# Deeper rings in the expert stage, and the last adds and last layer norm shared out among GpSimd, VectorE and ScalarE

A Trainium2 kernel in raw Bass, reviewed for correctness before it was run.

## The reference

~~~python
import numpy as np
import jax
import jax.numpy as jnp
def _softmax(x, axis=-1):
    return jax.nn.softmax(x, axis=axis)
def _gelu(x):
    return jax.nn.gelu(x, approximate=True)
def _silu(x):
    return jax.nn.silu(x)
def _sigmoid(x):
    return jax.nn.sigmoid(x)
def _layernorm(x, axis=-1, eps=1e-05):
    m = jnp.mean(x, axis=axis, keepdims=True)
    v = jnp.var(x, axis=axis, keepdims=True)
    return (x - m) / jnp.sqrt(v + eps)
def _scatter_add(tgt, idx, src, axis=0):
    return tgt.at[idx].add(src)
def _segment_sum(src, seg, n):
    return jax.ops.segment_sum(src, seg, n)
kernel_name = 'mk_seq_postln_d1_jaxref_r8_7190a7'
def setup_inputs(seed: int=0):
    np.random.seed(seed)
    _w = jnp.asarray
    def _L0_attn_setup():
        import jax, jax.numpy as jnp
        import numpy as np
        B, T, C, H = (2, 256, 128, 16)
        R = 32
        LORA_SCALE = 0.5
        HD = C // H
        def lora_linear(x, w, b, la, lb):
            return x @ w.T + b + LORA_SCALE * (x @ la.T @ lb.T)
        key = jax.random.key(seed)
        ks = jax.random.split(key, 8)
        std = 0.02
        return {'x': jax.random.normal(ks[0], (B, T, C), jnp.float32), 'w_attn': jax.random.normal(ks[1], (3 * C, C), jnp.float32) * std, 'b_attn': jnp.zeros((3 * C,), jnp.float32), 'la_attn': jax.random.normal(ks[2], (R, C), jnp.float32) * std, 'lb_attn': jax.random.normal(ks[3], (3 * C, R), jnp.float32) * std, 'w_proj': jax.random.normal(ks[4], (C, C), jnp.float32) * std, 'b_proj': jnp.zeros((C,), jnp.float32), 'la_proj': jax.random.normal(ks[5], (R, C), jnp.float32) * std, 'lb_proj': jax.random.normal(ks[6], (C, R), jnp.float32) * std}
    _L0_attn_in = _L0_attn_setup()
    def _L0_ffn_setup():
        import jax, jax.numpy as jnp
        import numpy as np
        NUM_EXPERTS = 8
        TOP_K = 2
        B, T, D, F = (4, 256, 128, 352)
        key = jax.random.key(seed)
        ks = jax.random.split(key, 5)
        return {'x': jax.random.normal(ks[0], (B, T, D), dtype=jnp.float32), 'router_w': jax.random.normal(ks[1], (D, NUM_EXPERTS), dtype=jnp.float32) * 0.02, 'gate_proj': jax.random.normal(ks[2], (NUM_EXPERTS, D, F), dtype=jnp.float32) * 0.02, 'up_proj': jax.random.normal(ks[3], (NUM_EXPERTS, D, F), dtype=jnp.float32) * 0.02, 'down_proj': jax.random.normal(ks[4], (NUM_EXPERTS, F, D), dtype=jnp.float32) * 0.02}
    _L0_ffn_in = _L0_ffn_setup()
    _d = {'L0_attn_x': _L0_attn_in['x'], 'L0_attn_w_attn': _L0_attn_in['w_attn'], 'L0_attn_b_attn': _L0_attn_in['b_attn'], 'L0_attn_la_attn': _L0_attn_in['la_attn'], 'L0_attn_lb_attn': _L0_attn_in['lb_attn'], 'L0_attn_w_proj': _L0_attn_in['w_proj'], 'L0_attn_b_proj': _L0_attn_in['b_proj'], 'L0_attn_la_proj': _L0_attn_in['la_proj'], 'L0_attn_lb_proj': _L0_attn_in['lb_proj'], 'L0_ffn_router_w': _L0_ffn_in['router_w'], 'L0_ffn_gate_proj': _L0_ffn_in['gate_proj'], 'L0_ffn_up_proj': _L0_ffn_in['up_proj'], 'L0_ffn_down_proj': _L0_ffn_in['down_proj']}
    _x0 = _d['L0_attn_x']
    _d['L0_attn_x'] = jax.random.normal(jax.random.fold_in(jax.random.key(seed), 1), (4, 512, 128), dtype=_x0.dtype)
    del _x0
    return _d
def reference(L0_attn_x, L0_attn_w_attn, L0_attn_b_attn, L0_attn_la_attn, L0_attn_lb_attn, L0_attn_w_proj, L0_attn_b_proj, L0_attn_la_proj, L0_attn_lb_proj, L0_ffn_router_w, L0_ffn_gate_proj, L0_ffn_up_proj, L0_ffn_down_proj):
    def _L0_attn_ref(x, w_attn, b_attn, la_attn, lb_attn, w_proj, b_proj, la_proj, lb_proj):
        import jax, jax.numpy as jnp
        import numpy as np
        B, T, C, H = (2, 256, 128, 16)
        R = 32
        LORA_SCALE = 0.5
        HD = C // H
        def lora_linear(x, w, b, la, lb):
            return x @ w.T + b + LORA_SCALE * (x @ la.T @ lb.T)
        Bsz, Tlen, Cdim = x.shape
        qkv = lora_linear(x, w_attn, b_attn, la_attn, lb_attn)
        q, k, v = jnp.split(qkv, 3, axis=2)
        rs = lambda t: t.reshape(Bsz, Tlen, H, HD).transpose(0, 2, 1, 3)
        q, k, v = (rs(q), rs(k), rs(v))
        att = jnp.einsum('bhqd,bhkd->bhqk', q, k) * (1.0 / np.sqrt(HD))
        causal = jnp.tril(jnp.ones((Tlen, Tlen), dtype=bool))
        att = jnp.where(causal[None, None], att, -jnp.inf)
        att = jax.nn.softmax(att, axis=-1)
        y = jnp.einsum('bhqk,bhkd->bhqd', att, v)
        y = y.transpose(0, 2, 1, 3).reshape(Bsz, Tlen, Cdim)
        return lora_linear(y, w_proj, b_proj, la_proj, lb_proj)
    def _L0_ffn_ref(x, router_w, gate_proj, up_proj, down_proj):
        import jax, jax.numpy as jnp
        import numpy as np
        NUM_EXPERTS = 8
        TOP_K = 2
        B, T, D, F = (4, 256, 128, 352)
        scores = jnp.einsum('btd,de->bte', x, router_w).astype(jnp.float32)
        probs = jax.nn.softmax(scores, axis=-1)
        routing_weights, routing_idx = jax.lax.top_k(probs, TOP_K)
        routing_weights = (routing_weights / jnp.sum(routing_weights, axis=-1, keepdims=True)).astype(x.dtype)
        one_hot = jax.nn.one_hot(routing_idx, NUM_EXPERTS, dtype=x.dtype)
        expert_w = jnp.einsum('btke,btk->bte', one_hot, routing_weights)
        dispatched = jnp.einsum('btd,btke->bted', x, one_hot)
        gate = jnp.einsum('bted,edf->btef', dispatched, gate_proj)
        up = jnp.einsum('bted,edf->btef', dispatched, up_proj)
        acts = jax.nn.silu(gate) * up
        expert_out = jnp.einsum('btef,efd->bted', acts, down_proj)
        return jnp.einsum('bted,bte->btd', expert_out, expert_w)
    x = L0_attn_x
    x = _layernorm(x + _L0_attn_ref(x, L0_attn_w_attn, L0_attn_b_attn, L0_attn_la_attn, L0_attn_lb_attn, L0_attn_w_proj, L0_attn_b_proj, L0_attn_la_proj, L0_attn_lb_proj), axis=-1)
    x = _layernorm(x + _L0_ffn_ref(x, L0_ffn_router_w, L0_ffn_gate_proj, L0_ffn_up_proj, L0_ffn_down_proj), axis=-1)
    return x
_drawn_inputs = setup_inputs
def setup_inputs(seed=0):
    import zlib
    import numpy as np
    out = dict(_drawn_inputs(seed))
    spreads = {'L0_attn_b_attn': (0.0, 0.398), 'L0_attn_b_proj': (0.0, 0.1)}
    factors = {'L0_attn_w_attn': 8.0,
     'L0_attn_la_attn': 8.0,
     'L0_attn_lb_attn': 8.0,
     'L0_attn_la_proj': 8.0,
     'L0_attn_lb_proj': 8.0,
     'L0_ffn_router_w': 8.0,
     'L0_ffn_gate_proj': 8.0,
     'L0_ffn_up_proj': 8.0,
     'L0_ffn_down_proj': 8.0}
    for name, (base, spread) in spreads.items():
        noise = np.random.default_rng([zlib.crc32(name.encode()), seed]).standard_normal(out[name].shape)
        drawn = base * np.exp(spread * noise) if base else spread * noise
        out[name] = jnp.asarray(drawn.astype(out[name].dtype))
    for name, factor in factors.items():
        out[name] = (out[name] * factor).astype(out[name].dtype)
    return out
~~~

## The kernel before

This version passed the check below.

Parts that the change does not touch are left out, as marked.

~~~python
from contextlib import ExitStack
import concourse.bass as bass
from concourse import mybir
ALU = mybir.AluOpType
ACT = mybir.ActivationFunctionType
F32 = mybir.dt.float32
BF16 = mybir.dt.bfloat16
I32 = mybir.dt.int32
U32 = mybir.dt.uint32
AX_X = mybir.AxisListType.X
P = 128
def causal_attention_then_top2_experts(
    nc: bass.Bass,
    x: bass.AP, w_attn: bass.AP, b_attn: bass.AP, la_attn: bass.AP, lb_attn: bass.AP,
    w_proj: bass.AP, b_proj: bass.AP, la_proj: bass.AP, lb_proj: bass.AP,
    router_w: bass.AP, gate_proj: bass.AP, up_proj: bass.AP, down_proj: bass.AP,
    out: bass.AP, parts_scratch: bass.AP, rows_scratch: bass.AP, chosen_scratch: bass.AP,
):
    B, T, C = x.shape
    H = 16
    D = C // H
    LORA_R = la_attn.shape[0]
    LORA_SCALE = 0.5
    SCALE = float(D) ** -0.5
    EPS = 1e-5
    NEG = -3.0e38
    E = router_w.shape[1]
    F = gate_proj.shape[2]
    TOKENS = B * T
    NT = TOKENS // P
    TB = T // P
    HQ = 4
    QPB = H // HQ
    G = B * QPB
    PARTS = 3
    PRODUCTS = 6
    Q_SLOTS = ((0, 3, 0), (3, 2, 1), (5, 1, 2))
    K_SLOTS = ((0, 3, None), (3, 2, None), (5, 1, None))
    HALF = P // 2
    FC = [(c, min(P, F - c)) for c in range(0, F, P)]
    NFC = len(FC)
    REGION = TOKENS + 2 * P
    MAX_TILES = TOKENS // P
    ET = (2 * TOKENS + E * (P - 1)) // P
    ROW = C + 2
    NO_ROW = 1 << 20
    ONE_ONE = 0x3F803F80
    RING = 6
    assert (T, C, D, TB, QPB) == (512, P, 8, 4, 4) and 3 * HALF // 8 == 24
    x_tiles = x.rearrange("b (t p) c -> p (b t) c", p=P)
    out_tiles = out.rearrange("b (t p) c -> p (b t) c", p=P)
    chosen = chosen_scratch.rearrange("(j t p) c -> j p t c", j=2, p=P)
    with ExitStack() as ctx:
        def sb(name, shape, dt=F32):
            return ctx.enter_context(nc.sbuf_tensor(name, shape, dt))
        def pb(name, shape, dt=F32):
            return ctx.enter_context(nc.psum_tensor(name, shape, dt))
        def sem(name):
            return ctx.enter_context(nc.semaphore(name))
        X = sb("X", [P, NT, C])
        WA = sb("WA", [P, 3, C])
        WP = sb("WP", [P, C])
        LB = sb("LB", [P, 4, LORA_R])
        LA = sb("LA", [LORA_R, 2, C])
        lbT = sb("lbT", [LORA_R, 4, P])
        WT = sb("WT", [P, 3, C])
        WPT = sb("WPT", [P, C])
        RW = sb("RW", [P, E])
# ... lines 69 to 78 left out
        PW = [(TB - kb) * P for kb in range(TB)]
        POFF = [HQ * sum(PW[:kb]) for kb in range(TB)]
# ... lines 81 to 86 left out
        EARLY = 8 * T
# ... lines 88 to 111 left out
        Y = reuse(TB, C)
        yT = reuse(T)
        XR = reuse(TB, C)
        stats = sb("stats", [P, TB, 6])
        mv2 = sb("mv2", [P, B, TB, 2])
        veps2 = sb("veps2", [P, B, TB])
        rstd2 = sb("rstd2", [P, B, TB])
        shift2 = sb("shift2", [P, B, TB])
        mv = sb("mv", [P, TB, 2])
# ... lines 121 to 156 left out
        fill_row = sb("fill_row", [P, E], I32)
        region_f = sb("region_f", [P, E])
        fill = sb("fill", [P, 2, ROW])
        free = Ks[:, :, :, :].rearrange("p g h t -> p (g h t)").bitcast(F32)
        GUW = free[:, 0:2 * E * F].rearrange("p (e w f) -> p e w f", e=E, w=2)
        DW = free[:, 2 * E * F:2 * E * F + E * NFC * C].rearrange("p (e k c) -> p e k c", e=E, k=NFC)
        taken = [0]
        def take(n):
            taken[0] += n
            return free_p[:, taken[0] - n:taken[0]]
        xg = take(RING * ROW).rearrange("p (n c) -> p n c", n=RING)
        xgT = take(2 * P).rearrange("p (n t) -> p n t", n=2)
        sg = take(2 * F).rearrange("p (n f) -> p n f", n=2)
        hid = take(2 * F).rearrange("p (n f) -> p n f", n=2)
        hT = take(2 * NFC * P).rearrange("p (n k t) -> p n k t", n=2, k=NFC)
        ys = take(3 * C).rearrange("p (n c) -> p n c", n=3)
        back = Qs[:, :, :, :].rearrange("p g c t -> p (g c t)").bitcast(F32)[:, 0:2 * B * TB * C].rearrange("p (b j t c) -> p b j t c", b=B, j=2, t=TB)
        slot = [pb(f"slot{i}", [P, 2 * T]) for i in range(3)]
        pvo = pb("pvo", [P, T])
        misc = pb("misc", [P, T])
        miscb = misc[:, :].bitcast(BF16)
        lb_loaded, w_loaded, late_loaded = sem("lb_loaded"), sem("w_loaded"), sem("late_loaded")
        x_loaded = [sem(f"x_loaded{b}") for b in range(B)]
        consts_ready, ident_ready, ident0 = sem("consts_ready"), sem("ident_ready"), sem("ident0")
        blanks_ready, blanked = sem("blanks_ready"), [sem(f"blanked{b}") for b in range(B)]
        zeroed = sem("zeroed")
        weights_full, weights_out = sem("weights_full"), sem("weights_out")
        xT_full, xT_out = sem("xT_full"), sem("xT_out")
        q_full, k_full, v_full = sem("q_full"), sem("k_full"), sem("v_full")
        q_out, k_out, v_out = sem("q_out"), sem("k_out"), sem("v_out")
        qsplit, ksplit, split_chain = sem("qsplit"), sem("ksplit"), sem("split_chain")
# ... lines 188 to 198 left out
        xb_ready, lists_ready = sem("xb_ready"), sem("lists_ready")
        fT_full, fT_out, proj_full = sem("fT_full"), sem("fT_out"), sem("proj_full")
        dchain = sem("dchain")
        stats_ready, veps_ready, rstd_ready = sem("stats_ready"), sem("veps_ready"), sem("rstd_ready")
        x1_ready, x1T_full, x1T_out, rows_copied = sem("x1_ready"), sem("x1T_full"), sem("x1T_out"), sem("rows_copied")
        router_full, hot_ready, gap_ready, egap_ready = sem("router_full"), sem("hot_ready"), sem("gap_ready"), sem("egap_ready")
        prefix_full, place_ready, numbered, scattered = sem("prefix_full"), sem("place_ready"), sem("numbered"), sem("scattered")
        fills_ready, tables_ready, filled = sem("fills_ready"), sem("tables_ready"), sem("filled")
        experts_loaded = sem("experts_loaded")
        xg_loaded = [sem(f"xg_loaded{i}") for i in range(RING)]
        xgT_full, xgT_ready = sem("xgT_full"), sem("xgT_ready")
        gate_full, gu_full, silu_done, h_ready = sem("gate_full"), sem("gu_full"), sem("silu_done"), sem("h_ready")
        hT_full, hT_ready, y_full, ys_ready = sem("hT_full"), sem("hT_ready"), sem("y_full"), sem("ys_ready")
        y_scattered = [sem(f"y_scattered{i}") for i in range(RING)]
        back_loaded = [sem(f"back_loaded{i}") for i in range(B)]
        first_added, both_added, shift_ready, norm2, out_stored = sem("first_added"), sem("both_added"), sem("shift_ready"), sem("norm2"), sem("out_stored")
        S_UNITS = [(3, 0, 2), (3, 2, 2), (2, 0, 2), (2, 2, 2), (1, 0, 4), (0, 0, 4)]
        T_UNITS = [(0, 0, 2), (0, 2, 2), (1, 0, 2), (1, 2, 2), (2, 0, 4), (3, 0, 4)]
        NU = len(S_UNITS)
        def s_view(u, n):
            qb, _, heads = S_UNITS[u]
            return slot[n][:, :].rearrange("p (h k) -> p h k", k=[128, 256, 512, 512][qb])[:, 0:heads, 0:(qb + 1) * P]
        def t_view(u, n):
            kb, _, heads = T_UNITS[u]
            return slot[n][:, :].rearrange("p (h k) -> p h k", k=[512, 512, 256, 128][kb])[:, 0:heads, 0:PW[kb]]
        def p_view(par, kb):
            return Pt[:, par, POFF[kb]:POFF[kb] + HQ * PW[kb]].rearrange("p (h q) -> p h q", h=HQ)
        def number_column(j):
            return rows[:, j, :, C:C + 1].rearrange("p t a -> p (t a)").bitcast(I32)
        W_DMAS = 3
        LATE_DMAS = 4
        STACK_DMAS = 2 * 2 * 16
        LOOP_FROM = 8
        LOOP_ENDS = LOOP_FROM + (ET - 1 - LOOP_FROM) // RING * RING
# ... lines 233 to 242 left out
        def _(sp):
# ... lines 244 to 251 left out
            for b in range(B):
                for s, split, slots in ((0, qsplit, Q_SLOTS), (1, ksplit, K_SLOTS)):
                    sp.wait_ge(split, b + 1)
                    dst = parts_scratch[b, s].rearrange("(p e) t -> p e t", e=PRODUCTS)
                    for first, n, part in slots:
                        src = parts[b][:, s, 0:n, :] if part is None else parts[b][:, s, part:part + 1, :].broadcast_to([P, n, T])
                        sp.dma_start(dst[:, first:first + n, :], src).then_inc(parts_stored[s][b], 16)
                sp.wait_ge(blanked[b], 1)
                for s in range(2):
                    sp.wait_ge(parts_stored[s][b], 16 * PARTS)
                    src = parts_scratch[b, s].rearrange("(j a r) t -> a r j t", a=2, r=D * PRODUCTS)
                    for a in range(2):
                        row = HALF * a + PARTS
                        if s == 0:
                            dst = Qs[row:row + D * PRODUCTS, QPB * b:QPB * (b + 1)].rearrange("p g c t -> p (g c) t")
                        else:
                            dst = Ks[row:row + D * PRODUCTS, QPB * b:QPB * (b + 1)].rearrange("p g (c a) t -> p a (g c) t", a=2)[:, a]
                        sp.dma_start(dst, src[a]).then_inc(stacks_loaded[b], 16)
# ... lines 270 to 283 left out
            for e in range(0, E, 2):
                at = sp.value_load(fill_row[0:1, e:e + 1], min_val=e * REGION, max_val=e * REGION + TOKENS)
                sp.dma_start(rows_scratch[bass.ds(at, 2 * P), :].rearrange("(p a) c -> p (a c)", a=2),
                             fill[:, :, :].rearrange("p a c -> p (a c)")).then_inc(filled, 16)
            sp.wait_ge(tables_ready, 1)
            sp.wait_ge(scattered, 16 + 2 * TB * B * 16)
            sp.wait_ge(filled, 16 * E)
            def load_rows(j, ring, index=None):
                at = sp.value_load(row_of[0:1, bass.ds(j, 1)], min_val=0, max_val=E * REGION - P)
                sp.dma_start(xg[:, ring, :], rows_scratch[bass.ds(at, P), :]).then_inc(xg_loaded[ring], 16)
            sp.wait_ge(pv_done, G)
            for j in range(RING):
                load_rows(j, j)
            with sp.Fori(1, ET // RING) as i:
                for r in range(RING):
                    sp.wait_ge(y_scattered[r], 16 * i)
                    load_rows(RING * i + r, r)
            for j in range(ET // RING * RING, ET):
                sp.wait_ge(y_scattered[j % RING], 16 * (j // RING))
                load_rows(j, j % RING)
            for r in range(RING):
                sp.wait_ge(y_scattered[r], 16 * len(range(r, ET, RING)))
            for b in range(B):
                for j in range(2):
                    sp.dma_start(back[:, b, j], chosen[j, :, b * TB:(b + 1) * TB, :]).then_inc(back_loaded[b], 16)
            for b in range(B):
                sp.wait_ge(norm2, b + 1)
                sp.dma_start(out_tiles[:, b * TB:(b + 1) * TB, :], X[:, b * TB:(b + 1) * TB, :]).then_inc(out_stored, 16)
            sp.wait_ge(out_stored, 16 * B)
        @block.gpsimd
        def _(pool):
            pool.dma_start(RW[:, :], router_w).then_inc(scattered, 16)
            pool.memset(identf[:, :], 0.0).then_inc(ident0, 1)
            pool.memset(maskb[:, :, :], 0.0).then_inc(ident0, 1)
            pool.wait_ge(ident0, 2)
            pool.affine_select(out=identf[:, :], in_=identf[:, :], compare_op=ALU.not_equal, fill=1.0,
                               base=0, pattern=[[-1, P]], channel_multiplier=1).then_inc(ident_ready, 1)
            pool.affine_select(out=maskb[:, :, :], in_=maskb[:, :, :], compare_op=ALU.is_ge, fill=NEG,
                               base=0, pattern=[[0, HQ], [-1, P]], channel_multiplier=1).then_inc(consts_ready, 1)
            pool.wait_ge(ident_ready, 1)
            pool.tensor_copy(identb[:, :], identf[:, :]).then_inc(consts_ready, 1)
            pool.memset(carry[:, :], 0.0)
# ... lines 326 to 340 left out
            pool.iota(lanes[:, :, :], pattern=[[0, TB], [1, E]], base=0, channel_multiplier=0,
                      allow_small_or_imprecise_dtypes=True)
            pool.iota(numbers[:, :, :], pattern=[[TOKENS, 2], [P, NT]], base=0, channel_multiplier=1)
            pool.iota(steps16[:, :, :], pattern=[[0, E], [P, MAX_TILES]], base=0, channel_multiplier=0,
                      allow_small_or_imprecise_dtypes=True)
# ... lines 346 to 358 left out
            for t in range(NT):
                last = pool.tensor_tensor(X[:, t, :], X[:, t, :], bp_rows[:, :], ALU.add)
            last.then_inc(xb_ready, 1)
            def wait_counted(semaphore, count_):
                pool.wait_ge(semaphore, count_)
                pool.sem_inc(pool_passed, 1)
            def split_max(g, par):
# ... lines 366 to 372 left out
                pool.wait_ge(mchain, 3 * g + 1)
                pool.tensor_tensor(r, m, p[0], ALU.subtract).then_inc(mchain, 1)
                wait_counted(mchain, 3 * g + 2)
                pool.tensor_copy(p[1], r).then_inc(mchain, 1)
                pool.wait_ge(mchain, 3 * g + 3)
                pool.tensor_tensor(p[2], r, p[1], ALU.subtract).then_inc(mparts_ready, 1)
            def select(g, par, kb):
                wait_counted(exp_done, NU * g + [2, 4, 5, 6][kb])
# ... lines 381 to 383 left out
            def inverse_deviation(b):
                wait_counted(stats_ready, b + 1)
                pool.tensor_scalar(veps[:, :], mv[:, :, 1], EPS, None, ALU.add).then_inc(veps_ready, 1)
                pool.wait_ge(veps_ready, b + 1)
                pool.tensor_tensor(rstd[:, :], veps[:, :], minus_half[:, :], ALU.pow).then_inc(rstd_ready, 1)
# ... lines 389 to 393 left out
            def scatter_rows(b, t):
# ... lines 395 to 398 left out
                for j in range(2):
                    pool.indirect_dma_start(rows_scratch, bass.IndirectOffsetOnAxis(place[:, j, t:t + 1], 0),
                                            rows[:, j, t, :], None).then_inc(scattered, 16)
            def step(g, k, end=None, chosen_before=None, scores=True):
                par = k % 2
                if not isinstance(g, int) or g >= 2:
                    wait_counted(pv_done, g - 1)
                pool.tensor_copy(vst[:, par].rearrange("p t h d -> p (t h d)"),
                                 V9[:, bass.ds(g, 1)].rearrange("p g t h d -> p (g t h d)")).then_inc(vst_ready, 1)
                if end is not None:
                    inverse_deviation(end)
                for kb in range(TB):
                    select(g, par, kb)
                    if kb == 1 and end is not None:
                        number_rows(end)
                    if kb == TB - 1 and scores:
                        split_max(g + 2, par)
                    if chosen_before is not None:
                        scatter_rows(chosen_before, kb)
            split_max(0, 0)
# ... lines 419 to 425 left out
                step(4 * b + 4, 2)
                step(4 * b + 5, 3, end=b)
                step(4 * b + 6, 0, chosen_before=b)
            step(G - 5, 1)
            step(G - 4, 2)
            step(G - 3, 3, end=B - 2)
            step(G - 2, 0, chosen_before=B - 2, scores=False)
            step(G - 1, 1, scores=False)
            inverse_deviation(B - 1)
            number_rows(B - 1)
            for t in range(TB):
                scatter_rows(B - 1, t)
            def scatter_results(j, ring):
                wait_counted(ys_ready, j + 1)
                pool.indirect_dma_start(chosen_scratch, bass.IndirectOffsetOnAxis(xg[:, ring, C:C + 1].bitcast(U32), 0),
                                        ys[:, ring % 3, :], None, bounds_check=2 * TOKENS - 1,
                                        oob_is_err=False).then_inc(y_scattered[ring], 16)
            with pool.Fori(0, ET // RING) as i:
                for r in range(RING):
                    scatter_results(RING * i + r, r)
            for j in range(ET // RING * RING, ET):
                scatter_results(j, j % RING)
            def last_deviation(b):
                pool.wait_ge(stats_ready, B + b + 1)
                pool.tensor_scalar(veps2[:, b], mv2[:, b, :, 1], EPS, None, ALU.add).then_inc(veps_ready, 1)
                pool.wait_ge(veps_ready, B + b + 1)
                pool.tensor_tensor(rstd2[:, b], veps2[:, b], minus_half[:, :], ALU.pow).then_inc(rstd_ready, 1)
            for b in range(B):
                pool.wait_ge(back_loaded[b], 32)
                xb = X[:, b * TB:(b + 1) * TB, :].rearrange("p t c -> p (t c)")
                pool.tensor_tensor(xb, xb, back[:, b, 0].rearrange("p t c -> p (t c)"), ALU.add).then_inc(first_added, 1)
                if b:
                    last_deviation(b - 1)
            last_deviation(B - 1)
        @block.scalar
        def _(act):
            for dst, src in ((LA[:, 1, :], la_proj), (WP[:, :], w_proj),
                             (bv_rows[:, :], b_attn[2 * C:3 * C].rearrange("(a c) -> a c", a=1).broadcast_to([P, C])),
                             (bp_rows[:, :], b_proj.rearrange("(a c) -> a c", a=1).broadcast_to([P, C]))):
                act.dma_start(dst, src).then_inc(late_loaded, 16)
            for b in range(B):
                act.wait_ge(xT_full, b + 1)
                if b >= 2:
                    act.wait_ge(v_full, b - 1)
                act.activation(xT[:, b % 2, :], misc[:, :], ACT.Copy).then_inc(xT_out, 1)
                for s, full, split, done in ((0, q_full, qsplit, q_out), (1, k_full, ksplit, k_out)):
                    act.wait_ge(full, b + 1)
                    if b == 0:
                        act.wait_ge(w_loaded, 16 * W_DMAS)
                    else:
                        act.wait_ge(split, b)
                    src = slot[2 * (b % 2)][:, s * T:(s + 1) * T]
                    act.activation(parts[b][:, s, 0, :], src, ACT.Identity, bias=bqk[:, s:s + 1]).then_inc(done, 1)
                    act.activation(qk[:, s, :], src, ACT.Identity, bias=bqk[:, s:s + 1]).then_inc(done, 1)
            def copy_mT(g, par):
                act.wait_ge(mT_full, g + 1)
                act.activation(mT[:, par, :], miscb[0:HQ * PARTS, 0:T], ACT.Copy).then_inc(mT_copied, 1)
                if isinstance(g, int) and g < 2:
                    act.wait_ge(mT_copied, g + 1)
# ... lines 485 to 487 left out
            def copy_pv(g):
                act.wait_ge(pv_done, g + 1)
                if not isinstance(g, int) or g >= 1:
                    act.wait_ge(yT_full, g)
                act.activation(pvs[:, :], pvo[:, :], ACT.Copy).then_inc(pvs_copied, 1)
            def copy_yT(b):
                act.wait_ge(fT_full, b + 1)
                act.activation(yT[:, :], misc[:, :], ACT.Copy).then_inc(fT_out, 1)
            def copy_x1(b):
                act.wait_ge(x1T_full, b + 1)
                act.activation(x1T[:, :], misc[:, :], ACT.Copy).then_inc(x1T_out, 1)
                act.activation(rows[:, 1, :, 0:C], rows[:, 0, :, 0:C], ACT.Copy).then_inc(rows_copied, 1)
                act.activation(X[:, bass.ds(b * TB, TB), :], rows[:, 0, :, 0:C], ACT.Copy).then_inc(rows_copied, 1)
            def exp_gap(b):
                act.wait_ge(gap_ready, b + 1)
                act.activation(egap[:, :], gap[:, :], ACT.Exp).then_inc(egap_ready, 1)
            def step(g, k, end=None, exps=True, pv=True, maxrows=True):
                par = k % 2
                for u in range(NU):
                    if exps:
# ... lines 508 to 511 left out
                        act.activation(p_view(par, kb)[:, h0:h0 + heads, :], t_view(u, (2 * u + 1) % 3), ACT.Exp,
                                       scale=SCALE).then_inc(exp_done, 1)
                    if u == 1 and maxrows:
                        copy_mT(g + 1, 1 - par)
                    if u == 2 and pv:
                        copy_pv(g - 1)
                    if u == 3 and end is not None and k == 3:
                        copy_x1(end)
                    if u == 4 and end is not None and k == 2:
                        copy_yT(end)
                    if u == 5 and end is not None and k == 3:
                        exp_gap(end)
            copy_mT(0, 0)
# ... lines 525 to 538 left out
            copy_x1(B - 1)
            exp_gap(B - 1)
            act.wait_ge(fills_ready, 1)
            for e in range(1, E, 2):
                at = act.value_load(fill_row[0:1, e:e + 1], min_val=e * REGION, max_val=e * REGION + TOKENS)
                act.dma_start(rows_scratch[bass.ds(at, 2 * P), :].rearrange("(p a) c -> p (a c)", a=2),
                              fill[:, :, :].rearrange("p a c -> p (a c)")).then_inc(filled, 16)
            def silu(s, two):
                act.wait_ge(gate_full, s + 1)
                if not isinstance(s, int) or s >= 2:
                    act.wait_ge(h_ready, s - 1)
                act.activation(sg[:, two, :], slot[two][:, 0:F], ACT.Silu).then_inc(silu_done, 1)
            def weigh(j, ring, freed):
                act.wait_ge(y_full, j + 1)
                if freed is not None:
                    act.wait_ge(y_scattered[(ring - 3) % RING], freed)
                act.activation(ys[:, ring % 3, :], pvo[:, 0:C], ACT.Copy, scale=xg[:, ring, C + 1:C + 2]).then_inc(ys_ready, 1)
            def expert_step(s, m, i=None):
                if not isinstance(s, int) or s < ET:
                    silu(s, m % 2)
                if not isinstance(s, int) or s >= 2:
                    j = s - 2
                    ring = (m - 2) % RING
                    if isinstance(s, int):
                        freed = 16 * ((j - 3) // RING + 1) if j >= 3 else None
                    else:
                        freed = 16 * ((j - 3 - (ring - 3) % RING) // RING + 1)
                    weigh(j, ring, freed)
            expert_steps(act, expert_step)
            for b in range(B):
                act.wait_ge(shift_ready, b + 1)
                for t in range(TB):
                    tile = X[:, b * TB + t, :]
                    last = act.activation(tile, tile, ACT.Identity, bias=shift2[:, b, t:t + 1], scale=rstd2[:, b, t:t + 1])
                last.then_inc(norm2, 1)
        @block.vector
        def _(dve):
            chain = [0]
            def link(instruction, carried=False):
                instruction.then_inc(dchain, 1)
                chain[0] += 1
                if loop[0] is None:
                    dve.wait_ge(dchain, chain[0])
                else:
                    dve.wait_ge(dchain, loop[0] * LINKS + chain[0])
                    if carried:
                        dve.sem_inc(dve_passed, 1)
            loop = [None]
            LINKS = 12
            dve.memset(blank_k[:, :, :].rearrange("p a t -> p (a t)").bitcast(F32), 0.0)
# ... lines 589 to 600 left out
            blank(0)
            dve.memset(pvo[:, :], 0.0)
            dve.memset(V9[:, :, :, :, D:D + 1], 1.0)
            dve.wait_ge(weights_full, 1)
            dve.tensor_scalar(lbT[:, :, :].rearrange("r j p -> r (j p)"), slot[1][0:LORA_R, 0:T], LORA_SCALE, None,
                              ALU.mult).then_inc(weights_out, 1)
            dve.wait_ge(weights_full, 2)
            dve.tensor_copy(WT[:, :, :].rearrange("p j c -> p (j c)"), slot[2][:, 0:3 * C]).then_inc(weights_out, 1)
            blank(1)
            for b in range(B):
                for s, ready, split in ((0, q_out, qsplit), (1, k_out, ksplit)):
                    high, mid, low = (parts[b][:, s, e, :] for e in range(PARTS))
                    dve.wait_ge(ready, 2 * (b + 1))
                    dve.tensor_tensor(rest[:, s, :], qk[:, s, :], high, ALU.subtract).then_inc(split_chain, 1)
                    dve.wait_ge(split_chain, 4 * b + 2 * s + 1)
                    dve.tensor_copy(mid, rest[:, s, :]).then_inc(split_chain, 1)
                    dve.wait_ge(split_chain, 4 * b + 2 * s + 2)
                    dve.tensor_tensor(low, rest[:, s, :], mid, ALU.subtract).then_inc(split, 1)
                dve.wait_ge(v_full, b + 1)
                if b == 0:
# ... lines 621 to 636 left out
            def normalize(g, i):
# ... lines 638 to 641 left out
                dve.tensor_tensor(Y[:, :, i * HQ * D:(i + 1) * HQ * D].rearrange("p t (h d) -> p t h d", h=HQ), v[:, :, :, 0:D],
                                  rl[:, :, :].rearrange("p t (h a) -> p t h a", a=1).broadcast_to([P, TB, HQ, D]),
                                  ALU.mult).then_inc(y_done, 1)
            def statistics(src, mean_variance):
                for t in range(TB):
# ... lines 647 to 663 left out
            def choose(b):
# ... lines 665 to 669 left out
                for t in range(TB):
                    last = dve.max_index(topi[:, t, :], top[:, t, :], sc[:, t, :])
                dve.tensor_tensor(gap[:, :], top[:, :, 1], top[:, :, 0], ALU.subtract).then_inc(gap_ready, 1)
                link(last)
                link(dve.tensor_copy(topf[:, :, :].rearrange("p j t -> p t j"), topi[:, :, 0:2]))
# ... lines 675 to 679 left out
                with nc.allow_low_precision(reason="counts up to four are exact in bf16"):
                    dve.tensor_reduce(hot_sum[:, :], hots[:, :, :].rearrange("p t e -> p e t"), AX_X, ALU.add).then_inc(hot_ready, 1)
            def place_rows(b):
                dve.wait_ge(prefix_full, b + 1)
# ... lines 684 to 695 left out
                dve.scalar_tensor_tensor(out=place[:, :, :], in0=topf[:, :, :], scalar=float(REGION), in1=rank[:, :, :],
                                         op0=ALU.mult, op1=ALU.add).then_inc(place_ready, 1)
            def step(g, k, end=None, scores=True, pv=True):
                par = k % 2
                for u in range(NU):
# ... lines 701 to 736 left out
            place_rows(B - 1)
            link(dve.tensor_tensor(fill_f[:, :], count[:, :], region_f[:, :], ALU.add))
            dve.tensor_copy(fill_row[:, :], fill_f[:, :]).then_inc(fills_ready, 1)
            link(dve.tensor_tensor(over[:, :, :], count[:, :].rearrange("p (e a) -> p e a", a=1).broadcast_to([P, E, MAX_TILES]),
                                   steps16[:, :, :], ALU.is_gt))
            link(dve.tensor_reduce(ntiles[:, :], over[:, :, :], AX_X, ALU.add))
            link(dve.tensor_tensor(prod8[:, :, :], lower[:, :, :], ntiles[:, :].rearrange("p (a e) -> p a e", a=1).broadcast_to([P, E, E]), ALU.mult))
            link(dve.tensor_reduce(ends[:, :], prod8[:, :, :], AX_X, ALU.add))
            link(dve.tensor_tensor(past[:, :, :], tile_no[:, :, :], ends[:, :].rearrange("p (a e) -> p a e", a=1).broadcast_to([P, ET, E]), ALU.is_ge))
            link(dve.tensor_tensor(pastn[:, :, :], past[:, :, :], ntiles[:, :].rearrange("p (a e) -> p a e", a=1).broadcast_to([P, ET, E]), ALU.mult))
            dve.tensor_reduce(expert_f[:, :], past[:, :, :], AX_X, ALU.add)
            link(dve.tensor_reduce(first_f[:, :], pastn[:, :, :], AX_X, ALU.add))
            link(dve.tensor_tensor(first_f[:, :], tile_no[:, :, 0], first_f[:, :], ALU.subtract))
            link(dve.tensor_scalar(behind[:, :], first_f[:, :], -1.0, ntiles[:, E - 1:E], ALU.mult, ALU.add))
            link(dve.tensor_tensor(behind[:, :], behind[:, :], past[:, :, E - 1], ALU.mult))
            link(dve.tensor_tensor(first_f[:, :], first_f[:, :], behind[:, :], ALU.add))
            link(dve.tensor_scalar(expert_f[:, :], expert_f[:, :], float(E - 1), None, ALU.min))
            link(dve.tensor_scalar(first_f[:, :], first_f[:, :], float(P), None, ALU.mult))
            dve.tensor_copy(expert_of[:, :], expert_f[:, :])
            dve.scalar_tensor_tensor(out=row_of[:, :], in0=expert_f[:, :], scalar=float(REGION), in1=first_f[:, :],
                                     op0=ALU.mult, op1=ALU.add).then_inc(tables_ready, 1)
            def copy_xT(j, two):
                dve.wait_ge(xgT_full, j + 1)
# ... lines 760 to 769 left out
            def hidden(s, two):
                dve.wait_ge(silu_done, s + 1)
                dve.wait_ge(gu_full, s + 1)
                dve.tensor_tensor(hid[:, two, :], slot[two][:, T:T + F], sg[:, two, :], ALU.mult).then_inc(h_ready, 1)
            def expert_step(s, m):
                static = isinstance(s, int)
                if not static or s + 1 < ET:
                    copy_xT(s + 1, (m + 1) % 2)
                if not static or 1 <= s <= ET:
                    copy_hT(s - 1, (m - 1) % 2)
                if not static or s < ET:
                    hidden(s, m % 2)
            copy_xT(0, 0)
            expert_steps(dve, expert_step)
            def shift(b):
                dve.wait_ge(rstd_ready, B + b + 1)
                dve.scalar_tensor_tensor(out=shift2[:, b], in0=mv2[:, b, :, 0], scalar=-1.0, in1=rstd2[:, b],
                                         op0=ALU.mult, op1=ALU.mult).then_inc(shift_ready, 1)
            for b in range(B):
                dve.wait_ge(first_added, b + 1)
                xb = X[:, b * TB:(b + 1) * TB, :].rearrange("p t c -> p (t c)")
                dve.tensor_tensor(xb, xb, back[:, b, 1].rearrange("p t c -> p (t c)"), ALU.add).then_inc(both_added, 1)
                dve.wait_ge(both_added, b + 1)
                statistics(X[:, b * TB:(b + 1) * TB, :], mv2[:, b])
                if b:
                    shift(b - 1)
            shift(B - 1)
        @block.tensor
        def _(pe):
            def transpose_x(b):
                pe.wait_ge(x_loaded[b], 16)
                if b:
                    pe.wait_ge(xT_out, b)
                for t in range(TB):
                    last = pe.transpose(misc[:, t * P:(t + 1) * P], X[:, b * TB + t, :], identf[:, :])
                last.then_inc(xT_full, 1)
            pe.wait_ge(ident_ready, 1)
            transpose_x(0)
            pe.wait_ge(lb_loaded, 32)
            for j in range(4):
                last = pe.transpose(slot[1][0:LORA_R, j * P:(j + 1) * P], LB[:, j, :], identf[:, :])
            last.then_inc(weights_full, 1)
            pe.wait_ge(w_loaded, 16 * W_DMAS)
# ... lines 813 to 898 left out
            def count_before(b):
# ... lines 900 to 908 left out
                pe.matmul(misc[:, TB * E:TB * E + E], onesb[:, :], hot_sum[:, :], start=False, stop=True,
                          skip_group_check=True).then_inc(prefix_full, 1)
            def step(g, k, end=None, scores=True, exps=True, maxrows_=True):
                static = isinstance(g, int)
                first = static and g == 0
# ... lines 914 to 1000 left out
            count_before(B - 1)
            def transpose_rows(j, ring):
                if isinstance(j, int):
                    pe.wait_ge(xg_loaded[ring], 16 * (j // RING + 1))
                else:
                    pe.wait_ge(xg_loaded[ring], 16 * ((j - ring) // RING + 1))
                if not isinstance(j, int) or j >= 1:
                    pe.wait_ge(xgT_ready, j)
                pe.transpose(misc[:, 0:P], xg[:, ring, 0:C], identf[:, :]).then_inc(xgT_full, 1)
            def gate_up(s, two, e):
                pe.wait_ge(xgT_ready, s + 1)
# ... lines 1012 to 1021 left out
            def down(j, two, e):
                pe.wait_ge(hT_ready, j + 1)
                if not isinstance(j, int) or j >= 1:
                    pe.wait_ge(ys_ready, j)
                for k, (f0, fn) in enumerate(FC):
                    last = pe.matmul(pvo[:, 0:C], hT[0:fn, two, k, :], DW[0:fn, bass.ds(e, 1), k, :].rearrange("p e c -> p (e c)"),
# ... lines 1028 to 1057 left out
_INS = ['L0_attn_x', 'L0_attn_w_attn', 'L0_attn_b_attn', 'L0_attn_la_attn', 'L0_attn_lb_attn', 'L0_attn_w_proj',
        'L0_attn_b_proj', 'L0_attn_la_proj', 'L0_attn_lb_proj', 'L0_ffn_router_w', 'L0_ffn_gate_proj',
        'L0_ffn_up_proj', 'L0_ffn_down_proj']
_OUTS = [((4, 512, 128), 'float32')]
def kernel(**inputs):
# ... lines 1063 to 1068 left out
    for name in _INS:
        a = _np.ascontiguousarray(inputs[name])
        arrays[f"in_{name}_dram"] = a
        args.append(nc.dram_tensor(f"in_{name}_dram", a.shape, _mybir.dt.from_np(a.dtype), kind="ExternalInput").ap())
    for i, (shape, dtype) in enumerate(_OUTS):
        dt = _mybir.dt.from_np(_np.dtype(dtype))
        args.append(nc.dram_tensor(f"out_{i}_dram", shape, dt, kind="ExternalOutput").ap())
    args.append(nc.dram_tensor("parts_scratch", (4, 2, 128 * 6, 512), _mybir.dt.bfloat16).ap())
    args.append(nc.dram_tensor("rows_scratch", (8 * (2048 + 256), 130), _mybir.dt.float32).ap())
    args.append(nc.dram_tensor("chosen_scratch", (2 * 2048, 128), _mybir.dt.float32).ap())
# ... lines 1079 to 1082 left out
~~~

## The change

The change keeps more expert tiles in flight: eight slots for gathered rows instead of six, and four slots for weighed results instead of three. It also shortens the tail. VectorE makes both expert adds for the first and last batch while GpSimd makes the first add only for batches 1 and 2, and the last batch's normalization is split between ScalarE (two tiles) and VectorE (two tiles). The store of the last batch waits for both engines through a raised count on `norm2`.

~~~diff
--- before.py
+++ after.py
@@ -44,9 +44,11 @@
     ET = (2 * TOKENS + E * (P - 1)) // P
     ROW = C + 2
     NO_ROW = 1 << 20
     ONE_ONE = 0x3F803F80
-    RING = 6
+    RING = 8
+    OUT_RING = 4
+    POOL_ADDS = (1, 2)
     assert (T, C, D, TB, QPB) == (512, P, 8, 4, 4) and 3 * HALF // 8 == 24
     x_tiles = x.rearrange("b (t p) c -> p (b t) c", p=P)
     out_tiles = out.rearrange("b (t p) c -> p (b t) c", p=P)
     chosen = chosen_scratch.rearrange("(j t p) c -> j p t c", j=2, p=P)
@@ -168,9 +170,9 @@
         xgT = take(2 * P).rearrange("p (n t) -> p n t", n=2)
         sg = take(2 * F).rearrange("p (n f) -> p n f", n=2)
         hid = take(2 * F).rearrange("p (n f) -> p n f", n=2)
         hT = take(2 * NFC * P).rearrange("p (n k t) -> p n k t", n=2, k=NFC)
-        ys = take(3 * C).rearrange("p (n c) -> p n c", n=3)
+        ys = take(OUT_RING * C).rearrange("p (n c) -> p n c", n=OUT_RING)
         back = Qs[:, :, :, :].rearrange("p g c t -> p (g c t)").bitcast(F32)[:, 0:2 * B * TB * C].rearrange("p (b j t c) -> p b j t c", b=B, j=2, t=TB)
         slot = [pb(f"slot{i}", [P, 2 * T]) for i in range(3)]
         pvo = pb("pvo", [P, T])
         misc = pb("misc", [P, T])
@@ -210,9 +212,9 @@
         gate_full, gu_full, silu_done, h_ready = sem("gate_full"), sem("gu_full"), sem("silu_done"), sem("h_ready")
         hT_full, hT_ready, y_full, ys_ready = sem("hT_full"), sem("hT_ready"), sem("y_full"), sem("ys_ready")
         y_scattered = [sem(f"y_scattered{i}") for i in range(RING)]
         back_loaded = [sem(f"back_loaded{i}") for i in range(B)]
-        first_added, both_added, shift_ready, norm2, out_stored = sem("first_added"), sem("both_added"), sem("shift_ready"), sem("norm2"), sem("out_stored")
+        first_added, shift_ready, norm2, out_stored = sem("first_added"), sem("shift_ready"), sem("norm2"), sem("out_stored")
         S_UNITS = [(3, 0, 2), (3, 2, 2), (2, 0, 2), (2, 2, 2), (1, 0, 4), (0, 0, 4)]
         T_UNITS = [(0, 0, 2), (0, 2, 2), (1, 0, 2), (1, 2, 2), (2, 0, 4), (3, 0, 4)]
         NU = len(S_UNITS)
         def s_view(u, n):
@@ -306,9 +308,9 @@
             for b in range(B):
                 for j in range(2):
                     sp.dma_start(back[:, b, j], chosen[j, :, b * TB:(b + 1) * TB, :]).then_inc(back_loaded[b], 16)
             for b in range(B):
-                sp.wait_ge(norm2, b + 1)
+                sp.wait_ge(norm2, b + 1 if b < B - 1 else B + 1)
                 sp.dma_start(out_tiles[:, b * TB:(b + 1) * TB, :], X[:, b * TB:(b + 1) * TB, :]).then_inc(out_stored, 16)
             sp.wait_ge(out_stored, 16 * B)
         @block.gpsimd
         def _(pool):
@@ -437,9 +439,9 @@
                 scatter_rows(B - 1, t)
             def scatter_results(j, ring):
                 wait_counted(ys_ready, j + 1)
                 pool.indirect_dma_start(chosen_scratch, bass.IndirectOffsetOnAxis(xg[:, ring, C:C + 1].bitcast(U32), 0),
-                                        ys[:, ring % 3, :], None, bounds_check=2 * TOKENS - 1,
+                                        ys[:, ring % OUT_RING, :], None, bounds_check=2 * TOKENS - 1,
                                         oob_is_err=False).then_inc(y_scattered[ring], 16)
             with pool.Fori(0, ET // RING) as i:
                 for r in range(RING):
                     scatter_results(RING * i + r, r)
@@ -449,15 +451,14 @@
                 pool.wait_ge(stats_ready, B + b + 1)
                 pool.tensor_scalar(veps2[:, b], mv2[:, b, :, 1], EPS, None, ALU.add).then_inc(veps_ready, 1)
                 pool.wait_ge(veps_ready, B + b + 1)
                 pool.tensor_tensor(rstd2[:, b], veps2[:, b], minus_half[:, :], ALU.pow).then_inc(rstd_ready, 1)
-            for b in range(B):
+            for b in POOL_ADDS:
                 pool.wait_ge(back_loaded[b], 32)
                 xb = X[:, b * TB:(b + 1) * TB, :].rearrange("p t c -> p (t c)")
                 pool.tensor_tensor(xb, xb, back[:, b, 0].rearrange("p t c -> p (t c)"), ALU.add).then_inc(first_added, 1)
-                if b:
-                    last_deviation(b - 1)
-            last_deviation(B - 1)
+            for b in range(B):
+                last_deviation(b)
         @block.scalar
         def _(act):
             for dst, src in ((LA[:, 1, :], la_proj), (WP[:, :], w_proj),
                              (bv_rows[:, :], b_attn[2 * C:3 * C].rearrange("(a c) -> a c", a=1).broadcast_to([P, C])),
@@ -550,25 +551,25 @@
                 act.activation(sg[:, two, :], slot[two][:, 0:F], ACT.Silu).then_inc(silu_done, 1)
             def weigh(j, ring, freed):
                 act.wait_ge(y_full, j + 1)
                 if freed is not None:
-                    act.wait_ge(y_scattered[(ring - 3) % RING], freed)
-                act.activation(ys[:, ring % 3, :], pvo[:, 0:C], ACT.Copy, scale=xg[:, ring, C + 1:C + 2]).then_inc(ys_ready, 1)
+                    act.wait_ge(y_scattered[(ring - OUT_RING) % RING], freed)
+                act.activation(ys[:, ring % OUT_RING, :], pvo[:, 0:C], ACT.Copy, scale=xg[:, ring, C + 1:C + 2]).then_inc(ys_ready, 1)
             def expert_step(s, m, i=None):
                 if not isinstance(s, int) or s < ET:
                     silu(s, m % 2)
                 if not isinstance(s, int) or s >= 2:
                     j = s - 2
                     ring = (m - 2) % RING
                     if isinstance(s, int):
-                        freed = 16 * ((j - 3) // RING + 1) if j >= 3 else None
+                        freed = 16 * ((j - OUT_RING) // RING + 1) if j >= OUT_RING else None
                     else:
-                        freed = 16 * ((j - 3 - (ring - 3) % RING) // RING + 1)
+                        freed = 16 * ((j - OUT_RING - (ring - OUT_RING) % RING) // RING + 1)
                     weigh(j, ring, freed)
             expert_steps(act, expert_step)
             for b in range(B):
                 act.wait_ge(shift_ready, b + 1)
-                for t in range(TB):
+                for t in range(TB if b < B - 1 else TB // 2):
                     tile = X[:, b * TB + t, :]
                     last = act.activation(tile, tile, ACT.Identity, bias=shift2[:, b, t:t + 1], scale=rstd2[:, b, t:t + 1])
                 last.then_inc(norm2, 1)
         @block.vector
@@ -785,16 +786,23 @@
                 dve.wait_ge(rstd_ready, B + b + 1)
                 dve.scalar_tensor_tensor(out=shift2[:, b], in0=mv2[:, b, :, 0], scalar=-1.0, in1=rstd2[:, b],
                                          op0=ALU.mult, op1=ALU.mult).then_inc(shift_ready, 1)
             for b in range(B):
-                dve.wait_ge(first_added, b + 1)
                 xb = X[:, b * TB:(b + 1) * TB, :].rearrange("p t c -> p (t c)")
-                dve.tensor_tensor(xb, xb, back[:, b, 1].rearrange("p t c -> p (t c)"), ALU.add).then_inc(both_added, 1)
-                dve.wait_ge(both_added, b + 1)
+                if b in POOL_ADDS:
+                    dve.wait_ge(first_added, POOL_ADDS.index(b) + 1)
+                else:
+                    dve.wait_ge(back_loaded[b], 32)
+                    link(dve.tensor_tensor(xb, xb, back[:, b, 0].rearrange("p t c -> p (t c)"), ALU.add))
+                link(dve.tensor_tensor(xb, xb, back[:, b, 1].rearrange("p t c -> p (t c)"), ALU.add))
                 statistics(X[:, b * TB:(b + 1) * TB, :], mv2[:, b])
                 if b:
                     shift(b - 1)
             shift(B - 1)
+            for t in range(TB // 2, TB):
+                tile = X[:, (B - 1) * TB + t, :]
+                last = dve.tensor_scalar(tile, tile, mv2[:, B - 1, t, 0:1], rstd2[:, B - 1, t:t + 1], ALU.subtract, ALU.mult)
+            last.then_inc(norm2, 1)
         @block.tensor
         def _(pe):
             def transpose_x(b):
                 pe.wait_ge(x_loaded[b], 16)
~~~

## The check

The check is the build for the chip, then a run in the instruction-level simulator with its race detector on. The run must end, and the outputs must be finite and agree with the reference within bounds. The ways it can end:

A. it passes
B. a data race: two accesses to the same memory (SBUF, PSUM or DRAM) that nothing orders, a PSUM bank conflict among them
C. a semaphore race: a wait that different increments can meet, or an increment or clear that is not ordered with a wait and can change what the wait sees
D. deadlock or hang: instructions wait on each other for ever, whether the build finds the cycle, the simulator stops, or the run times out
E. NaN or inf turns up in an output or on the way
F. wrong values: finite, but they differ from the reference by more than the check allows
G. a read of memory that was never written or still holds another tile's data, or an access out of bounds
H. the build refuses the kernel: no space, an operand or instruction that the hardware rules do not allow, or a check of the builder such as low-precision accumulation
I. the chip stops the program with an error

## The review, before the run

**`norm2`, the place that deserves the least trust.** Before, ScalarE alone raised it, once per batch. Now VectorE also raises it, after its two tiles of the last batch: `last.then_inc(norm2, 1)`. SP waits with `sp.wait_ge(norm2, b + 1 if b < B - 1 else B + 1)`, that is 1, 2, 3, 5.

The total is right: ScalarE gives 4 and VectorE 1, so the wait for 5 needs every increment. The waits for 1, 2 and 3 assume that VectorE's increment arrives last, and no line makes it so.

- VectorE reaches its increment through `shift(B - 1)`, which waits for `rstd_ready` 8 from GpSimd. GpSimd's `last_deviation` waits for `stats_ready` and `veps_ready`. Nothing on that path waits for ScalarE's normalization.
- ScalarE starts batch 2 when `shift_ready` is 3. VectorE issues `shift(2)` after `statistics` of batch 3, just before `shift(3)`.
- ScalarE then has four activations of 128 columns, each with two pointer operands. By the Trainium skill's page "ScalarE: Activation LUTs" each takes about 480 ns, less about 93 ns of overlap, so about 1.6 µs for the batch.
- Meanwhile VectorE needs two small GpSimd operations, `shift(3)` and two 128-column `tensor_scalar` operations. That may well be shorter.

If so, `norm2` reads 2 + 1 = 3 while ScalarE is still writing `X` of batch 2. SP passes its wait for 3 and stores half-normalized rows. Even with kinder timing, the increment is unordered with SP's three earlier waits. This is a wait that different increments can meet. The unsafe store of `X` is the data race behind it.

**Expert rings.** ET = 5112 // 128 = 39. With `RING = 8`, the SP and GpSimd loops cover tiles 0 to 31 and the static tails cover 32 to 38. `LOOP_ENDS` is 8 + 30 // 8 * 8 = 32.
- SP's load of tile 32 waits for `y_scattered[0]` ≥ 64, which tiles 0, 8, 16 and 24 give.
- `weigh` inside the loop: j = 6 waits on slot 2 for 16; j = 8 on slot 4 for 16; j = 12 on slot 0 for 32. Each is exactly the scatter of tile j − 4, the last user of that `ys` slot. The static formula agrees.
- The next increment of a `y_scattered` semaphore needs the reload that SP allows only after its own wait. It also follows ScalarE's earlier `weigh` in program order. Safe.

**Space.** The takes sum to 1040 + 256 + 704 + 704 + 768 + 512 = 3984 words. The definition of `free_p` is not shown. The `Pt` buffer, its likely base, holds 2 × 5120 elements, or 10240 words in fp32. It fits if that is the base.

**First adds.** GpSimd adds for batches 1 and 2 after `back_loaded[b]` reaches 32. VectorE waits for `first_added` 1 and 2, by `POOL_ADDS.index(b) + 1`. For batches 0 and 3 VectorE waits for `back_loaded[b]` itself and links its two dependent adds. The batches occupy disjoint parts of `X`.

**`dchain`.** `link` counts whatever it issues, so replacing `both_added` with it keeps the wait value exact outside a loop.

**Deadlock.** GpSimd finishes both adds before `last_deviation(0)`. VectorE's batch 1 needs only the first of those adds, and `shift(0)` comes after it, before batch 2. There is no cycle.

**Last batch.** ScalarE takes tiles 0 and 1, VectorE tiles 2 and 3. `mv2` and `rstd2` are ordered by the `rstd_ready` wait in `shift(B - 1)`. (x − mean) · rstd equals ScalarE's scale-and-bias form, and both scalars are fp32 [P, 1].

**Build.** There are more unrolled `value_load` calls, and three semaphores are added on balance. Neither looks near a limit.

A 8%, B 9%, C 74%, D 2%, E 0.5%, F 2%, G 1%, H 3%, I 0.5%

Forecast: C

## The result

The version failed with a semaphore race.

~~~text
SemaphoreRace: DVE (I-2805) increments semaphore 217:norm2 from 3 to 4 and is not ordered after SP (I-670)'s wait for it >= 1, which can be met by Activation (I-1981) (incremented it to 1) and also by this update: on hardware the wait may pass after either.
~~~

## The repair

A later version passed the same check. Against the failing version:

~~~diff
--- before.py
+++ after.py
@@ -207,19 +207,19 @@
         prefix_full, place_ready, numbered, scattered = sem("prefix_full"), sem("place_ready"), sem("numbered"), sem("scattered")
         fills_ready, tables_ready, filled = sem("fills_ready"), sem("tables_ready"), sem("filled")
         experts_loaded = sem("experts_loaded")
         xg_loaded = [sem(f"xg_loaded{i}") for i in range(RING)]
         xgT_full, xgT_ready = sem("xgT_full"), sem("xgT_ready")
         gate_full, gu_full, silu_done, h_ready = sem("gate_full"), sem("gu_full"), sem("silu_done"), sem("h_ready")
         hT_full, hT_ready, y_full, ys_ready = sem("hT_full"), sem("hT_ready"), sem("y_full"), sem("ys_ready")
         y_scattered = [sem(f"y_scattered{i}") for i in range(RING)]
         back_loaded = [sem(f"back_loaded{i}") for i in range(B)]
-        first_added, shift_ready, norm2, out_stored = sem("first_added"), sem("shift_ready"), sem("norm2"), sem("out_stored")
+        first_added, shift_ready, norm2, last_half, out_stored = sem("first_added"), sem("shift_ready"), sem("norm2"), sem("last_half"), sem("out_stored")
         S_UNITS = [(3, 0, 2), (3, 2, 2), (2, 0, 2), (2, 2, 2), (1, 0, 4), (0, 0, 4)]
         T_UNITS = [(0, 0, 2), (0, 2, 2), (1, 0, 2), (1, 2, 2), (2, 0, 4), (3, 0, 4)]
         NU = len(S_UNITS)
         def s_view(u, n):
             qb, _, heads = S_UNITS[u]
             return slot[n][:, :].rearrange("p (h k) -> p h k", k=[128, 256, 512, 512][qb])[:, 0:heads, 0:(qb + 1) * P]
         def t_view(u, n):
             kb, _, heads = T_UNITS[u]
             return slot[n][:, :].rearrange("p (h k) -> p h k", k=[512, 512, 256, 128][kb])[:, 0:heads, 0:PW[kb]]
@@ -303,19 +303,21 @@
             for j in range(ET // RING * RING, ET):
                 sp.wait_ge(y_scattered[j % RING], 16 * (j // RING))
                 load_rows(j, j % RING)
             for r in range(RING):
                 sp.wait_ge(y_scattered[r], 16 * len(range(r, ET, RING)))
             for b in range(B):
                 for j in range(2):
                     sp.dma_start(back[:, b, j], chosen[j, :, b * TB:(b + 1) * TB, :]).then_inc(back_loaded[b], 16)
             for b in range(B):
-                sp.wait_ge(norm2, b + 1 if b < B - 1 else B + 1)
+                sp.wait_ge(norm2, b + 1)
+                if b == B - 1:
+                    sp.wait_ge(last_half, 1)
                 sp.dma_start(out_tiles[:, b * TB:(b + 1) * TB, :], X[:, b * TB:(b + 1) * TB, :]).then_inc(out_stored, 16)
             sp.wait_ge(out_stored, 16 * B)
         @block.gpsimd
         def _(pool):
             pool.dma_start(RW[:, :], router_w).then_inc(scattered, 16)
             pool.memset(identf[:, :], 0.0).then_inc(ident0, 1)
             pool.memset(maskb[:, :, :], 0.0).then_inc(ident0, 1)
             pool.wait_ge(ident0, 2)
             pool.affine_select(out=identf[:, :], in_=identf[:, :], compare_op=ALU.not_equal, fill=1.0,
@@ -795,19 +797,19 @@
                     link(dve.tensor_tensor(xb, xb, back[:, b, 0].rearrange("p t c -> p (t c)"), ALU.add))
                 link(dve.tensor_tensor(xb, xb, back[:, b, 1].rearrange("p t c -> p (t c)"), ALU.add))
                 statistics(X[:, b * TB:(b + 1) * TB, :], mv2[:, b])
                 if b:
                     shift(b - 1)
             shift(B - 1)
             for t in range(TB // 2, TB):
                 tile = X[:, (B - 1) * TB + t, :]
                 last = dve.tensor_scalar(tile, tile, mv2[:, B - 1, t, 0:1], rstd2[:, B - 1, t:t + 1], ALU.subtract, ALU.mult)
-            last.then_inc(norm2, 1)
+            last.then_inc(last_half, 1)
         @block.tensor
         def _(pe):
             def transpose_x(b):
                 pe.wait_ge(x_loaded[b], 16)
                 if b:
                     pe.wait_ge(xT_out, b)
                 for t in range(TB):
                     last = pe.transpose(misc[:, t * P:(t + 1) * P], X[:, b * TB + t, :], identf[:, :])
                 last.then_inc(xT_full, 1)
~~~

## Which parts matter

Each of these was run through the same check:

- only the part of the repair at lines 216 to 216 (from `first_added, shift_ready, norm2, out_stored = sem("first_added"), sem(`) of the failing version: failed with a semaphore race, as before
- the repair without its part at lines 312 to 312 (from `sp.wait_ge(norm2, b + 1 if b < B - 1 else B + 1)`) of the failing version: deadlocked ("DeadlockException: Deadlock detected! / simulate(): machine quiescent with 5 timeline(s) still parked — deadlock: /   core 0 I-6058: parked on SemWait { wait: SyncWait { sync_type: semaphore, id: 97, ant_name: Some("barrier_Pool_Activation_PE_DVE_SP_release"), wait_mode: sem_ge_imm, wait_value: Some(1), wait_reg: None }, receive_overhead_ns: 4 }")
- the repair without its part at lines 804 to 804 (from `last.then_inc(norm2, 1)`) of the failing version: failed with a semaphore race, as before

## Why

**The fault.** The semaphore `norm2` has two producers that nothing orders against each other. ScalarE raises it once per batch, four times in all, through `last.then_inc(norm2, 1)` after its activations. The change adds a fifth increment: VectorE's `last.then_inc(norm2, 1)` after its two `tensor_scalar` tiles of the last batch.

SP waits for 1, 2, 3 and then 5: `sp.wait_ge(norm2, b + 1 if b < B - 1 else B + 1)`. The wait for 5 is sound, because it needs all five increments. The first three waits mean "ScalarE has finished batch b", and for all three that is sure only if VectorE's increment comes after ScalarE's third.

No line makes that so. VectorE reaches its increment after `shift(B - 1)`, which waits for `rstd_ready` from GpSimd. GpSimd's `last_deviation` waits for `stats_ready` and `veps_ready`. Neither path waits for `norm2`, for SP's stores, or for ScalarE's normalization.

**The message.** The only wait for `norm2` >= 1 in the printed code is SP's, for batch 0. In the simulated run Activation met it by raising `norm2` to 1. VectorE's single increment then took it from 3 to 4, so three ScalarE increments had come first. In that schedule the counts happened to be harmless for the waits for 1, 2 and 3. The detector objects because VectorE's increment is not ordered after the wait, so on another timing it could be the one that meets it.

**The repair.** VectorE's half gets its own semaphore, `last_half`, and the change has three parts.
- The declaration adds `last_half`. Alone it still failed with the semaphore race, since nothing used the new name.
- VectorE's increment becomes `last.then_inc(last_half, 1)`. This removes the second producer. The repair without this line still failed with the semaphore race. In that mix `last_half` is also never raised, though SP waits for it, but the race is what was reported.
- SP's waits become `sp.wait_ge(norm2, b + 1)`, and for the last batch also `sp.wait_ge(last_half, 1)`. Without this part the run deadlocked. SP's fourth wait still asks for 5, ScalarE's four trips give 4, and no other increment of `norm2` remains. The message names an instruction parked on the barrier release semaphore. That fits the other engines waiting at a barrier for SP, but the parked instructions are not listed by engine.

The increment and the waits therefore have to move together, and both need the declaration. The repair without the declaration was not run.

This is a cure and does more than quiet the check. `norm2` and `last_half` now have one producer each, and ScalarE raises `norm2` in program order, so the value b + 1 means ScalarE has finished its part of batches 0 to b. The last store waits for both halves.

**What has nothing to do with it.** `RING = 8`, `OUT_RING = 4`, the `ys` slots and the `freed` counts, `POOL_ADDS` and the use of `link` in place of `both_added` all stay as they are in the version that passes. The split of the last batch, which brought in the second producer, stays too; only the way its end is signalled changes.

**Not settled.** The runs do not show whether a store of a half-normalized batch would occur under other timing. They also do not show whether the detector would have reported a data race on `X` had it gone on.

## On a chip

It could do harm: if VectorE's increment lands before ScalarE has finished an earlier batch, SP's wait can pass early and the DMA can store rows of `X` that are not yet normalized, giving wrong output. This rests on the code, on the tool's words that on hardware the wait may pass after either increment, and on the Trainium skill's page "Trainium Architecture — The Big Picture", by which engines run independently and are ordered only through semaphores. No run shows the wrong values.

## The review in hindsight

The forecast and the cause were right. The deciding step was to list every producer of `norm2`, check what value each wait needs, and follow VectorE's path back: "Nothing on that path waits for ScalarE's normalization." It also put the race ahead of timing: "Even with kinder timing, the increment is unordered with SP's three earlier waits." That is what the tool reported, and it named the wait for 1.

Two details were looser. The review said the waits for 1, 2 and 3 "assume that VectorE's increment arrives last". They need only that it comes after ScalarE's third. In the run VectorE took `norm2` from 3 to 4, ahead of ScalarE's fourth increment, and those three waits were met by ScalarE alone. The timing sketch in which `norm2` reads 2 + 1 = 3 during batch 2 was therefore not the simulated schedule. It was offered as a possibility, and the conclusion did not depend on it.

## What to carry to other kernels

When work is split so that a second engine raises a semaphore that used to have one producer, check the earlier, smaller waits as well as the final total. A wait for n below the total of a shared count does not say whose increments arrived unless something orders the producers. Give the new producer its own semaphore and wait on both. Move the increment and the wait values together: moving the increment without the wait deadlocked here, and moving the wait without the increment kept the race.
